# A change to a kernel

A Trainium2 kernel in Tile for eight cores. Each change is traced through the code before it is run; then its result is given, and at the end why.

## The inputs

From the reference program:

~~~python
kernel_name = 'mk_flamingo_gated_d1_seqx_r4_38a899'
~~~

The reference program's inputs, by name, type and shape, before any split over the cores:

~~~text
x: bfloat16 [8, 256, 256]
ctx_512: bfloat16 [8, 256, 128]
g_xattn: bfloat16 [1]
g_ffn: bfloat16 [1]
L0_xattn_Wq: bfloat16 [256, 256]
L0_xattn_bq: bfloat16 [256]
L0_xattn_Wk: bfloat16 [128, 256]
L0_xattn_bk: bfloat16 [256]
L0_xattn_Wv: bfloat16 [128, 256]
L0_xattn_bv: bfloat16 [256]
L0_xattn_Wo: bfloat16 [256, 256]
L0_xattn_bo: bfloat16 [256]
L0_ffn_w1: bfloat16 [8, 256, 704]
L0_ffn_w3: bfloat16 [8, 256, 704]
L0_ffn_w2: bfloat16 [8, 704, 256]
~~~

## The kernel

This version passes the check below.

~~~python
from concourse import bass, mybir
from concourse.libnrt import ArmIdentity, get_dma_mask_from_physical
BF = mybir.dt.bfloat16
F32 = mybir.dt.float32
ALU = mybir.AluOpType
ACT = mybir.ActivationFunctionType
AX = mybir.AxisListType
GROUPS = [list(range(8))]
EIGHT = ("core_a", "core_b", "hbm")
PLACE = {a.logical: a.pa for a in (ArmIdentity(k, n=128) for k in range(128))}
LIMIT = 78.0
F0 = (0, 384)
FN = (384, 320)
def split_mask(mask, n):
    engines = [k for k in range(16) if mask >> k & 1]
    return [sum(1 << k for k in engines[i::n]) for i in range(n)]
def input_shard_spec():
    return {
        "x": (EIGHT, None, None),
        "ctx_512": (EIGHT, None, None),
        "L0_ffn_w1": (EIGHT, None, None),
        "L0_ffn_w3": (EIGHT, None, None),
        "L0_ffn_w2": (EIGHT, None, None),
    }
def kernel(tc, ins, outs):
    nc = tc.nc
    with (
        tc.sbuf_pool(name="const", bufs=1) as cp,
        tc.sbuf_pool(name="work", bufs=2) as wp,
        tc.sbuf_pool(name="pt", bufs=8) as ptp,
        tc.psum_pool(name="ps_s", bufs=2) as pss,
        tc.psum_pool(name="ps_m", bufs=4) as psm,
    ):
        with tc.manual_schedule():
            body(tc, nc, ins, outs[0], cp, wp, ptp, pss, psm)
def body(tc, nc, ins, out, cp, wp, ptp, pss, psm):
    xcr = cp.tile([128, 2, 256], BF, name="xcr")
    x2r = cp.tile([128, 2, 256], BF, name="x2r")
    every = cp.tile([128, 2, 8, 256], BF, name="every")
    safe_all = cp.tile([16, 8, 4], BF, name="safe_all")
    xcr_x = cp.tile([128, 2, 256], BF, name="xcr_x")
    x2r_x = cp.tile([128, 2, 256], BF, name="x2r_x")
    every_x = cp.tile([128, 2, 8, 256], BF, name="every_x")
    brow = cp.tile([128, 2, 16, 32], BF, name="brow")
    nc.vector.memset(brow[:], 0.0)
    ones = cp.tile([128, 256], BF, name="ones")
    nc.vector.memset(ones[:], 1.0)
    zeros = cp.tile([128, 272], BF, name="zeros")
    nc.vector.memset(zeros[:], 0.0)
    wk_pad = cp.tile([128, 16, 32], BF, name="wk_pad")
    nc.vector.memset(wk_pad[:, :, 16:32], 0.0)
    wq_pad = cp.tile([128, 2, 16, 32], BF, name="wq_pad")
    nc.vector.memset(wq_pad[:, :, :, 16:32], 0.0)
    member = cp.tile([128, 4], BF, name="member")
    nc.vector.memset(member[:], 0.0)
    for j in range(4):
        nc.vector.memset(member[32 * j:32 * j + 32, j:j + 1], 1.0)
    bv_row = cp.tile([128, 256], BF, name="bv_row")
    nc.vector.memset(bv_row[:], 0.0)
    wo = cp.tile([128, 3, 256], BF, name="wo")
    nc.vector.memset(wo[:, 2, :], 0.0)
    v_aug = cp.tile([128, 2, 16, 17], BF, name="v_aug")
    nc.vector.memset(v_aug[:, :, :, 16:17], 1.0)
    x_sb = cp.tile([128, 2, 256], BF, name="x_sb")
    x_in = ins["x"][0, :, :].rearrange("(p t) d -> t p d", t=2)
    nc.sync.dma_start(out=x_sb[:, 0, :], in_=x_in[0])
    ctx_sb = cp.tile([128, 2, 128], BF, name="ctx_sb")
    nc.scalar.dma_start(out=ctx_sb[:], in_=ins["ctx_512"][0, :, :].rearrange("(p k) c -> p k c", k=2))
    wk_sb = cp.tile([128, 256], BF, name="wk_sb")
    nc.sync.dma_start(out=wk_sb[:], in_=ins["L0_xattn_Wk"][:, :])
    wq_sb = cp.tile([128, 2, 256], BF, name="wq_sb")
    nc.scalar.dma_start(out=wq_sb[:], in_=ins["L0_xattn_Wq"][:, :].rearrange("(k p) c -> p k c", p=128))
    nc.scalar.preload_act_table(ACT.Exp)
    nc.sync.dma_start(out=x_sb[:, 1, :], in_=x_in[1])
    wv_sb = cp.tile([128, 256], BF, name="wv_sb")
    nc.sync.dma_start(out=wv_sb[:], in_=ins["L0_xattn_Wv"][:, :])
    nc.sync.dma_start(out=bv_row[0:1, :], in_=ins["L0_xattn_bv"][:].unsqueeze(0))
    nc.sync.dma_start(out=wo[0:1, 2, :], in_=ins["L0_xattn_bo"][:].unsqueeze(0))
    nc.sync.dma_start(out=wo[:, 0:2, :], in_=ins["L0_xattn_Wo"][:, :].rearrange("(k p) o -> p k o", p=128))
    g_sb = cp.tile([128, 2], BF, name="g_sb")
    nc.sync.dma_start(out=g_sb[:, 0:1], in_=ins["g_xattn"][:].unsqueeze(0).partition_broadcast(128))
    nc.sync.dma_start(out=g_sb[:, 1:2], in_=ins["g_ffn"][:].unsqueeze(0).partition_broadcast(128))
    w1_sb = cp.tile([128, 2, 704], BF, name="w1_sb")
    w3_sb = cp.tile([128, 2, 704], BF, name="w3_sb")
    w2_sb = cp.tile([128, 6, 256], BF, name="w2_sb")
    nc.sync.dma_start(out=w1_sb[:], in_=ins["L0_ffn_w1"][0, :, :].rearrange("(k p) f -> p k f", p=128))
    nc.sync.dma_start(out=w3_sb[:], in_=ins["L0_ffn_w3"][0, :, :].rearrange("(k p) f -> p k f", p=128))
    nc.sync.dma_start(out=w2_sb[:, 0:5, :], in_=ins["L0_ffn_w2"][0, 0:640, :].rearrange("(k p) f -> p k f", p=128))
    nc.sync.dma_start(out=w2_sb[0:64, 5, :], in_=ins["L0_ffn_w2"][0, 640:704, :])
    mhalf = cp.tile([128, 1], F32, name="mhalf")
    nc.gpsimd.memset(mhalf[:], -0.5)
    for i, b in ((1, "L0_xattn_bk"), (0, "L0_xattn_bq")):
        nc.gpsimd.dma_start(out=brow[0:1, i, :, 0:16], in_=ins[b][:].unsqueeze(0).rearrange("o (h i) -> o h i", i=16))
    ident = cp.tile([128, 128], BF, name="ident")
    nc.gpsimd.affine_select(
        out=ident[:], in_=ones[:, 0:128], compare_op=ALU.is_equal, fill=0.0, base=0,
        pattern=[[-1, 128]], channel_multiplier=1,
    )
    tg = cp.tile([128, 2], F32, name="tg")
    warm = psm.tile([128, 256], F32, name="warm", tag="m")
    def warm_up(n):
        for _ in range(n):
            nc.tensor.matmul(warm[:], lhsT=ones[:, 0:128], rhs=ones[:], start=True, stop=True)
    def turn(src, dst, evac):
        n = src.shape[1] // 128
        ps = psm.tile([128, n, 128], BF, name="ps_t", tag="m")
        for k in range(n):
            nc.tensor.transpose(ps[:, k, :], src[:, k * 128:(k + 1) * 128], ident[:])
        evac(out=dst, in_=ps[:])
    def rstd(var, name, eps=1e-5):
        rs = wp.tile([128, 1], F32, name=name)
        nc.gpsimd.tensor_scalar(out=rs[:], in0=var, scalar1=eps, scalar2=None, op0=ALU.add)
        nc.gpsimd.tensor_tensor(out=rs[:], in0=rs[:], in1=mhalf[:], op=ALU.pow)
        return rs
    ctxT = cp.tile([128, 2, 128], BF, name="ctxT")
    kT = cp.tile([128, 4, 256], BF, name="kT")
    km = cp.tile([128, 4], F32, name="km")
    km4 = cp.tile([128, 4, 4], BF, name="km4")
    qTs = [cp.tile([128, 4, 128], BF, name=f"qT{t}") for t in range(2)]
    safes = [cp.tile([128, 1], F32, name=f"safe{g}") for g in range(4)]
    mvs = [cp.tile([128, 2], F32, name=f"mv{t}") for t in range(2)]
    xnTs = [cp.tile([128, 2, 128], BF, name=f"xnT{t}") for t in range(2)]
    wk_l = wk_pad[:].rearrange("p h i -> p (h i)")
    wq_l = wq_pad[:].rearrange("p k h i -> p k (h i)")
    b_l = brow[:].rearrange("p b h i -> p b (h i)")
    V, A = nc.vector.tensor_copy, nc.scalar.copy
    def stats(t):
        st = wp.tile([128, 6], F32, name="st")
        nc.vector.bn_stats(out=st[:], in_=x_sb[:, t, :])
        nc.vector.bn_aggr(out=mvs[t][:], in_=st[:])
        return rstd(mvs[t][:, 1:2], "rs")
    def normed(t, rs):
        xn = wp.tile([128, 256], BF, name="xn")
        nc.vector.tensor_scalar(out=xn[:], in0=x_sb[:, t, :], scalar1=mvs[t][:, 0:1], scalar2=rs[:], op0=ALU.subtract, op1=ALU.mult)
        return xn
    def bias(ps, b, c, n):
        nc.tensor.matmul(ps, lhsT=b_l[:, b, c * 128:(c + 1) * 128], rhs=ones[:, 0:n], start=True, stop=False)
    def idle(ps, n):
        for _ in range(n):
            nc.tensor.matmul(ps, lhsT=zeros[:, 0:128], rhs=ones[:, 0:ps.shape[1]], start=False, stop=False)
    def key(ps, c):
        nc.tensor.matmul(ps, lhsT=wk_l[:, c * 128:(c + 1) * 128], rhs=ctxT[:], start=False, stop=True)
    def query(ps, t, c):
        for k in range(2):
            nc.tensor.matmul(ps, lhsT=wq_l[:, k, c * 128:(c + 1) * 128], rhs=xnTs[t][:, k, :], start=False, stop=(k == 1))
    def bound_keys(c, n):
        nc.vector.tensor_reduce(out=km[:, c:c + n], in_=kT[:, c:c + n, :], axis=AX.X, op=ALU.max, apply_absolute_value=True)
        nc.gpsimd.tensor_tensor(
            out=km4[:, c:c + n, :], in0=km[:, c:c + n].unsqueeze(2).to_broadcast([128, n, 4]),
            in1=member[:].unsqueeze(1).to_broadcast([128, n, 4]), op=ALU.mult,
        )
    def largest(qm, src):
        nc.vector.tensor_reduce(out=qm, in_=src, axis=AX.X, op=ALU.max, apply_absolute_value=True)
    def bound(c2, qm, b_ps):
        pr = wp.tile([128, 2, 4], BF, name="pr")
        nc.vector.tensor_tensor(
            out=pr[:], in0=km4[:, 2 * c2:2 * c2 + 2, :], in1=qm[:].unsqueeze(2).to_broadcast([128, 2, 4]), op=ALU.mult,
        )
        nc.tensor.matmul(b_ps, lhsT=ones[:, 0:128], rhs=pr[:].rearrange("p c j -> p (c j)"), start=True, stop=True)
    def judge(g, b_ps, limit):
        ok = wp.tile([128, 8], F32, name="ok")
        nc.vector.tensor_scalar(
            out=ok[:], in0=b_ps, scalar1=limit, scalar2=None, op0=ALU.is_le, op1=ALU.min, accum_out=safes[g][:],
        )
    def queries(t, c2, extra=0):
        ps = psm.tile([128, 264], F32, name="q_ps", tag="m")
        for cc in range(2):
            q = ps[:, cc * 128:cc * 128 + 128]
            bias(q, 0, c2 * 2 + cc, 128)
            idle(q, extra)
            query(q, t, c2 * 2 + cc)
        return ps
    def largest_queries(ps):
        qm = wp.tile([128, 2], F32, name="qm")
        largest(qm[:], ps[:, 0:256].rearrange("p (c q) -> p c q", c=2))
        return qm
    def judge_queries(t, c2, ps):
        judge(2 * t + c2, ps[:, 256:264], 4.0 * LIMIT)
    def judge_queries(t, c2, ps):
        judge(2 * t + c2, ps[:, 256:264], 4.0 * LIMIT)
    def keep_queries(t, c2, ps, scale=1.0):
        nc.vector.tensor_scalar(
            out=qTs[t][:, c2 * 2:c2 * 2 + 2, :], in0=ps[:, 0:256].rearrange("p (c q) -> p c q", c=2),
            scalar1=scale, scalar2=0.25, op0=ALU.mult, op1=ALU.mult,
        )
    def values(extra=0):
        ps = psm.tile([128, 2, 256], F32, name="ps_v", tag="m")
        for k in range(2):
            nc.tensor.matmul(ps[:, k, :], lhsT=ctxT[:, k, :], rhs=wv_sb[:], start=True, stop=False)
            idle(ps[:, k, :], extra)
            nc.tensor.matmul(ps[:, k, :], lhsT=ones[:, 0:128], rhs=bv_row[:], start=False, stop=True)
        return ps
    def keep_values(ps):
        nc.vector.tensor_copy(out=v_aug[:, :, :, 0:16], in_=ps[:].rearrange("p k (h i) -> p k h i", i=16))
    pts = {}
    o_pss = {}
    ys = {}
    oTs = {}
    rls = {}
    def scores_in(n, shift=None):
        t, c2, jp = n // 4, n // 2 % 2, n % 2
        s_ps = pss.tile([128, 2, 2, 2, 128], F32, name="s_ps", tag="s")
        if shift is not None:
            for jj in range(2):
                j = jp * 2 + jj
                for cc in range(2):
                    nc.tensor.matmul(
                        s_ps[:, jj, cc, :, :], lhsT=minus[32 * j:32 * j + 16, :],
                        rhs=shift[32 * j:32 * j + 16, c2 * 2 + cc, :].unsqueeze(1).to_broadcast([16, 2, 128]),
                        start=(cc == 0), stop=False,
                    )
        for cc in range(2):
            for kc in range(2):
                for jj in range(2):
                    j, c = jp * 2 + jj, c2 * 2 + cc
                    nc.tensor.matmul(
                        s_ps[:, jj, cc, kc, :],
                        lhsT=kT[32 * j:32 * j + 16, c, kc * 128:(kc + 1) * 128],
                        rhs=qTs[t][32 * j:32 * j + 16, c, :],
                        start=(shift is None), stop=(shift is None or (cc == 1 and kc == 1)),
                    )
        return s_ps
    def scores_out(n, s_ps, shift=None):
        t, c2 = n // 4, n // 2 % 2
        pt = ptp.tile([128, 2, 2, 2, 128], BF, name="pt")
        if n < 6 and shift is None:
            nc.scalar.activation(out=pt[:], in_=s_ps[:], func=ACT.Exp, scale=safes[n // 2][:])
        else:
            nc.scalar.activation(out=pt[:], in_=s_ps[:], func=ACT.Exp)
        pts[n] = pt
    def scores(n, shift=None):
        scores_out(n, scores_in(n, shift), shift)
    def weighted(n, extra=0):
        t, c2, jp = n // 4, n // 2 % 2, n % 2
        if n % 4 == 0:
            o_pss[t] = psm.tile([128, 16, 17], F32, name="o_ps", tag="m")
        o_ps = o_pss[t]
        hs = slice(c2 * 8, c2 * 8 + 8)
        if jp == 0:
            nc.tensor.matmul(o_ps[:, hs, :], lhsT=zeros[:, 0:128], rhs=zeros[:, 0:136], start=True, stop=False)
        for _ in range(extra):
            nc.tensor.matmul(o_ps[:, hs, :], lhsT=zeros[:, 0:128], rhs=zeros[:, 0:136], start=False, stop=False)
        for jj in range(2):
            for cc in range(2):
                h = (c2 * 2 + cc) * 4 + jp * 2 + jj
                for kc in range(2):
                    nc.tensor.matmul(
                        o_ps[:, h, :], lhsT=pts[n][:, jj, cc, kc, :], rhs=v_aug[:, kc, h, :],
                        start=False, stop=(jp == 1 and jj == 1 and cc == 1 and kc == 1),
                    )
    def normalise(t, c2):
        hs = slice(c2 * 8, c2 * 8 + 8)
        o_ps = o_pss[t]
        if c2 == 0:
            oTs[t] = wp.tile([128, 2, 128], BF, name="oT")
            rls[t] = wp.tile([128, 16], F32, name="rl")
        rl = rls[t]
        nc.vector.reciprocal(out=rl[:, hs], in_=o_ps[:, hs, 16])
        on = wp.tile([128, 8, 16], BF, name="on")
        nc.vector.tensor_tensor(out=on[:], in0=o_ps[:, hs, 0:16], in1=rl[:, hs].unsqueeze(2).to_broadcast([128, 8, 16]), op=ALU.mult)
        turn(on[:].rearrange("p h i -> p (h i)"), oTs[t][:, c2:c2 + 1, :], V)
    def project_bias(t):
        ys[t] = psm.tile([128, 256], F32, name="y_ps", tag="m")
        nc.tensor.matmul(ys[t][:], lhsT=ones[:, 0:128], rhs=wo[:, 2, :], start=True, stop=False)
    def project(t, c2):
        nc.tensor.matmul(ys[t][:], lhsT=oTs[t][:, c2, :], rhs=wo[:, c2, :], start=False, stop=(c2 == 1))
    def send_x2(t, xc_to, x2_to, sems):
        x2 = wp.tile([128, 256], BF, name="x2")
        total = wp.tile([128, 1], F32, name="total")
        nc.vector.scalar_tensor_tensor(
            out=x2[:], in0=ys[t][:], scalar=tg[:, 0:1], in1=x_sb[:, t, :], op0=ALU.mult, op1=ALU.add, accum_out=total[:],
        )
        xc = wp.tile([128, 256], BF, name="xc")
        nc.vector.tensor_scalar(out=xc[:], in0=x2[:], scalar1=256.0, scalar2=total[:], op0=ALU.mult, op1=ALU.subtract)
        a = cc_.remote_dma_broadcast_einops(xc_to[:, t, :], xc[:], remote_sem=sems[0], rearrange="R (S i) d -> S (R i) d")
        b = cc_.remote_dma_broadcast_einops(x2_to[:, t, :], x2[:], remote_sem=sems[1], rearrange="R (S i) d -> S (R i) d")
        return a, b
    hs_sb = [cp.tile([128, 768], BF, name=f"h{t}") for t in range(2)]
    def ffn_in(xc, evac):
        sq = wp.tile([128, 256], BF, name="sq")
        var = wp.tile([128, 1], F32, name="var")
        nc.scalar.activation(out=sq[:], in_=xc, func=ACT.Square, scale=1.0 / 16.0, accum_out=var[:])
        rs = rstd(var[:], "rsf", 65536e-5)
        xT = wp.tile([128, 2, 128], BF, name="xTf")
        turn(xc, xT[:], evac)
        return rs, xT
    def gate(rs):
        scal = wp.tile([128, 1], F32, name="scal")
        nc.gpsimd.tensor_tensor(out=scal[:], in0=rs[:], in1=tg[:, 1:2], op=ALU.mult)
        return scal
    def ffn_up(w, xT, q):
        f0, n = F0[q], FN[q]
        if q == 0:
            p = pss.tile([128, 1024], F32, name="gu_ps", tag="s")
        else:
            p = psm.tile([128, 512], F32, name="gu_ps", tag="m")
        for k in range(2):
            nc.tensor.matmul(p[:, 0:n], lhsT=xT[:, k, :], rhs=w[:, k, f0:f0 + n], start=(k == 0), stop=(k == 1))
        return p
    def ffn_act(t, q, rs, g_ps, u_ps):
        f0, n = F0[q], FN[q]
        sg = wp.tile([128, 384], BF, name="sg")
        nc.scalar.activation(out=sg[:, 0:n], in_=g_ps[:, 0:n], func=ACT.Silu, scale=rs[:])
        nc.vector.tensor_tensor(out=hs_sb[t][:, f0:f0 + n], in0=sg[:, 0:n], in1=u_ps[:, 0:n], op=ALU.mult)
    def ffn_turn(t, q, hT, evac):
        turn(hs_sb[t][:, q * 384:(q + 1) * 384], hT[:, q * 3:q * 3 + 3, :], evac)
    def ffn_down(f_ps, hT, q):
        for f in range(q * 3, q * 3 + 3):
            nc.tensor.matmul(f_ps[:], lhsT=hT[:, f, :], rhs=w2_sb[:, f, :], start=(f == 0), stop=(f == 5))
    def ffn_out(x2, f_ps, scal):
        res = wp.tile([128, 256], BF, name="res")
        nc.vector.scalar_tensor_tensor(out=res[:], in0=f_ps[:], scalar=scal[:], in1=x2, op0=ALU.mult, op1=ALU.add)
        return res
    out_t = out[:, :, :].rearrange("b (p t) d -> t p b d", t=2)
    def send_home(t, res, sems):
        for arm in tc.SwitchCoreId([mybir.EngineType.Pool, mybir.EngineType.SP], n=128):
            me = arm.logical % 8
            first = arm.logical - me
            home = PLACE[first]
            assert all(PLACE[first + r].die_id == home.die_id for r in range(4))
            sem = sems[0] if me < 4 else sems[-1]
            cc_.remote_dma_fused([
                bass.RemoteDMATransfer(
                    dma_engine_mask=mask,
                    srcs=[res[b * 16:(b + 1) * 16, :]],
                    dsts=[bass.Dst(every[me * 16:(me + 1) * 16, t, b, :], rid=arm.pa.rid, pnc=home.pnc, write_sem=sem.sem)],
                )
                for b, mask in enumerate(split_mask(get_dma_mask_from_physical(arm.pa.phys, home.phys), 8))
            ])
            if me == 0:
                n = len(sems)
                for i in range(n):
                    lo, hi = i * 8 // n, (i + 1) * 8 // n
                    cc_.wait_inc(sems[i], sum(
                        get_dma_mask_from_physical(PLACE[first + r].phys, home.phys).bit_count() for r in range(lo, hi)
                    ), acquire=[every[lo * 16:hi * 16, t, :, :]])
                    nc.sync.dma_start(out=out_t[t][lo * 16:hi * 16], in_=every[lo * 16:hi * 16, t, :, :])
    warm_up(8)
    bn0 = wp.tile([128, 6], F32, name="bn")
    nc.vector.bn_stats(out=bn0[:], in_=x_sb[:, 0, :])
    nc.vector.bn_aggr(out=mvs[0][:], in_=bn0[:])
    rs0 = rstd(mvs[0][:, 1:2], "rs")
    turn(ctx_sb[:].rearrange("p k c -> p (k c)"), ctxT[:], A)
    nc.vector.tensor_copy(out=wk_pad[:, :, 0:16], in_=wk_sb[:].rearrange("p (h i) -> p h i", i=16))
    k0 = [pss.tile([128, 1024], F32, name="k0_ps", tag="s") for c in range(2)]
    for c in range(2):
        bias(k0[c][:, 0:256], 1, c, 256)
    for c in range(2):
        key(k0[c][:, 0:256], c)
        nc.scalar.copy(out=kT[:, c, :], in_=k0[c][:, 0:256])
    nc.vector.tensor_copy(out=wq_pad[:, :, :, 0:16], in_=wq_sb[:].rearrange("p k (h i) -> p k h i", i=16))
    xn0 = normed(0, rs0)
    bn1 = wp.tile([128, 6], F32, name="bn")
    nc.vector.bn_stats(out=bn1[:], in_=x_sb[:, 1, :])
    nc.vector.bn_aggr(out=mvs[1][:], in_=bn1[:])
    rs1 = rstd(mvs[1][:, 1:2], "rs")
    turn(xn0[:], xnTs[0][:], V)
    q00 = [psm.tile([128, 136], F32, name="q00_ps", tag="m") for c in range(2)]
    for c in range(2):
        bias(q00[c][:, 0:128], 0, c, 128)
    for c in range(2):
        query(q00[c][:, 0:128], 0, c)
    bound_keys(0, 2)
    qm00 = wp.tile([128, 2], F32, name="qm")
    for c in range(2):
        nc.scalar.mul(out=qTs[0][:, c, :], in_=q00[c][:, 0:128], mul=0.25)
        largest(qm00[:, c:c + 1], qTs[0][:, c, :])
    with tc.collective(replica_groups=GROUPS, shared_outs=[xcr[:], x2r[:], every[:], safe_all[:], xcr_x[:], x2r_x[:], every_x[:]], sems=14) as cc_:
        k1 = psm.tile([128, 2, 256], F32, name="k1_ps", tag="m")
        for c in range(2):
            bias(k1[:, c, :], 1, c + 2, 256)
            key(k1[:, c, :], c + 2)
        nc.scalar.copy(out=kT[:, 2:4, :], in_=k1[:])
        s0 = scores_in(0)
        q01 = queries(0, 1)
        bound(0, qm00, q00[1][:, 128:136])
        judge(0, q00[1][:, 128:136], LIMIT)
        scores_out(0, s0)
        qm01 = largest_queries(q01)
        bound_keys(2, 2)
        scores(1)
        keep_queries(0, 1, q01)
        v_ps = values(1)
        bound(1, qm01, q01[:, 256:264])
        xn1 = normed(1, rs1)
        judge_queries(0, 1, q01)
        turn(xn1[:], xnTs[1][:], V)
        keep_values(v_ps)
        scores(2)
        q10 = queries(1, 0, 2)
        keep_queries(1, 0, q10)
        qm10 = largest_queries(q10)
        scores(3)
        q11 = queries(1, 1, 2)
        bound(0, qm10, q10[:, 256:264])
        judge_queries(1, 0, q10)
        qm11 = largest_queries(q11)
        weighted(0, 4)
        scores(4)
        bound(1, qm11, q11[:, 256:264])
        judge_queries(1, 1, q11)
        keep_queries(1, 1, q11, safes[3][:])
        weighted(1, 4)
        nc.gpsimd.memset(w2_sb[64:128, 5, :], 0.0)
        safe4 = cp.tile([128, 4], BF, name="safe4")
        for g in range(4):
            nc.gpsimd.tensor_copy(out=safe4[:, g:g + 1], in_=safes[g][:])
        isafe = cc_.remote_dma_broadcast_einops(safe_all[:], safe4[0:16, :], remote_sem=cc_.sems[7], repeat="R p f -> S p R f")
        weighted(2, 4)
        nc.scalar.activation(out=tg[:], in_=g_sb[:], func=ACT.Tanh)
        scores(5)
        for t in range(2):
            nc.gpsimd.memset(hs_sb[t][:, 704:768], 0.0)
        weighted(3, 4)
        project_bias(0)
        normalise(0, 0)
        project(0, 0)
        scores(6)
        normalise(0, 1)
        weighted(4, 4)
        project(0, 1)
        scores(7)
        ia, ib = send_x2(0, xcr, x2r, cc_.sems[0:2])
        weighted(5, 4)
        project_bias(1)
        normalise(1, 0)
        weighted(6, 4)
        project(1, 0)
        weighted(7)
        nc.scalar.preload_act_table(ACT.Silu)
        cc_.wait_inc(cc_.sems[7], isafe, acquire=[safe_all[:]])
        cc_.wait_inc(cc_.sems[0], ia, acquire=[xcr[:, 0, :]])
        normalise(1, 1)
        rsA, xTA = ffn_in(xcr[:, 0, :], A)
        project(1, 1)
        ja, jb = send_x2(1, xcr, x2r, cc_.sems[2:4])
        gA0 = ffn_up(w1_sb, xTA, 0)
        uA0 = ffn_up(w3_sb, xTA, 0)
        gA1 = ffn_up(w1_sb, xTA, 1)
        uA1 = ffn_up(w3_sb, xTA, 1)
        scalA = gate(rsA)
        cc_.wait_inc(cc_.sems[1], ib, acquire=[x2r[:, 0, :]])
        unsafe = cp.tile([1, 1], mybir.dt.int32, name="unsafe")
        least = cp.tile([1, 1], F32, name="least")
        nc.vector.tensor_reduce(out=least[:], in_=safe_all[0:1, :, :].rearrange("p r f -> p (r f)"), axis=AX.X, op=ALU.min)
        nc.vector.tensor_scalar(out=unsafe[:], in0=least[:], scalar1=0.5, scalar2=None, op0=ALU.is_lt)
        ffn_act(0, 0, rsA, gA0, uA0)
        ffn_act(0, 1, rsA, gA1, uA1)
        cc_.wait_inc(cc_.sems[2], ja, acquire=[xcr[:, 1, :]])
        rsB, xTB = ffn_in(xcr[:, 1, :], V)
        hTA = wp.tile([128, 6, 128], BF, name="hT")
        ffn_turn(0, 0, hTA, A)
        ffn_turn(0, 1, hTA, V)
        gB0 = ffn_up(w1_sb, xTB, 0)
        uB0 = ffn_up(w3_sb, xTB, 0)
        gB1 = ffn_up(w1_sb, xTB, 1)
        fA = psm.tile([128, 256], F32, name="f_ps", tag="m")
        ffn_down(fA, hTA, 0)
        uB1 = ffn_up(w3_sb, xTB, 1)
        scalB = gate(rsB)
        ffn_act(1, 0, rsB, gB0, uB0)
        ffn_act(1, 1, rsB, gB1, uB1)
        hTB = wp.tile([128, 6, 128], BF, name="hT")
        ffn_turn(1, 0, hTB, A)
        ffn_down(fA, hTA, 1)
        ffn_turn(1, 1, hTB, V)
        resA = ffn_out(x2r[:, 0, :], fA, scalA)
        send_home(0, resA, [cc_.sems[4]])
        fB = psm.tile([128, 256], F32, name="f_ps", tag="m")
        ffn_down(fB, hTB, 0)
        ffn_down(fB, hTB, 1)
        cc_.wait_inc(cc_.sems[3], jb, acquire=[x2r[:, 1, :]])
        resB = ffn_out(x2r[:, 1, :], fB, scalB)
        send_home(1, resB, [cc_.sems[5], cc_.sems[6]])
        _, (flag,) = nc.values_load_multi_w_load_instructions(
            unsafe[:],
            engines=[mybir.EngineType.PE, mybir.EngineType.Activation, mybir.EngineType.DVE, mybir.EngineType.Pool, mybir.EngineType.SP],
            min_val=0, max_val=1,
        )
        with tc.If(flag > 0):
            minus = cp.tile([128, 128], BF, name="minus")
            nc.vector.memset(minus[:], -1.0)
            incs = []
            for t in range(2):
                mrep = wp.tile([128, 2, 2, 2, 2, 32], BF, name="mrep")
                nc.vector.memset(mrep[:], 0.0)
                for c2 in range(2):
                    for jp in range(2):
                        s_ps = pss.tile([128, 2, 2, 256], F32, name="sq_ps", tag="s")
                        for jj in range(2):
                            j = jp * 2 + jj
                            for cc in range(2):
                                nc.tensor.matmul(
                                    s_ps[:, jj, cc, :], lhsT=qTs[t][32 * j:32 * j + 16, c2 * 2 + cc, :],
                                    rhs=kT[32 * j:32 * j + 16, c2 * 2 + cc, :], start=True, stop=True,
                                )
                        m = wp.tile([128, 2, 2], F32, name="m")
                        nc.vector.tensor_reduce(out=m[:], in_=s_ps[:], axis=AX.X, op=ALU.max)
                        for cc in range(2):
                            nc.vector.tensor_scalar(
                                out=mrep[:, c2, cc, jp, :, 0:16], in0=m[:, :, cc].unsqueeze(2).to_broadcast([128, 2, 16]),
                                scalar1=1.0 / 16.0, scalar2=None, op0=ALU.mult,
                            )
                mT = wp.tile([128, 4, 128], BF, name="mT")
                turn(mrep[:].rearrange("p a b c d i -> p (a b c d i)"), mT[:], V)
                for n in range(4 * t, 4 * t + 4):
                    scores(n, mT)
                    weighted(n)
                project_bias(t)
                for c2 in range(2):
                    normalise(t, c2)
                    project(t, c2)
                incs.append(send_x2(t, xcr_x, x2r_x, cc_.sems[8 + 2 * t:10 + 2 * t]))
            for t in range(2):
                for k, r in enumerate((xcr_x, x2r_x)):
                    cc_.wait_inc(cc_.sems[8 + 2 * t + k], incs[t][k], acquire=[r[:, t, :]])
                rs, xT = ffn_in(xcr_x[:, t, :], V)
                scal = gate(rs)
                hT = wp.tile([128, 6, 128], BF, name="hT")
                f_ps = psm.tile([128, 256], F32, name="f_ps", tag="m")
                for q in range(2):
                    g_ps, u_ps = ffn_up(w1_sb, xT, q), ffn_up(w3_sb, xT, q)
                    ffn_act(t, q, rs, g_ps, u_ps)
                    ffn_turn(t, q, hT, V)
                for q in range(2):
                    ffn_down(f_ps, hT, q)
                res = ffn_out(x2r_x[:, t, :], f_ps, scal)
                inc = cc_.remote_dma_broadcast_einops(
                    every_x[:, t, :, :], res[:], remote_sem=cc_.sems[12 + t], repeat="R (b i) d -> S (R i) b d", sizes={"b": 8},
                )
                cc_.wait_inc(cc_.sems[12 + t], inc, acquire=[every_x[:, t, :, :]])
                nc.scalar.dma_start(out=out_t[t], in_=every_x[:, t, :, :])
~~~

## The check

Each version is built for the chip and then run in the instruction-level simulator with its race detector on. The run must end, and the outputs must be finite and agree with the reference within bounds. A version can fail by a data race, a semaphore race, a deadlock, NaN or inf, wrong values, a read of memory that it has not written, or a refusal by the build. The simulator fills memory that was never written with NaN and refuses most reads of bytes that still belong to an earlier tile. Tile gives a tile its slot at its first write; tiles of one tag take their slots in the order in which the code first writes them, while other ready work may be reordered; a deadlock over slots is found when the kernel is built. The race detector takes semaphore waits and drains, with what follows from them, as order. Queue order serves between TensorE's matmuls and transposes, except in the row-tile case below; on another engine it does not order a compute instruction's write after an earlier compute instruction's read, whatever the distance. It also counts as data races, when nothing orders them, two engines on one PSUM bank and 32-partition quadrant, reads included; two matmuls from different row tiles of one tiling mode into one bank and quadrant; and two Pool instructions in which different Q7 cores both read or both write the same 16 partitions, the cores being counted from each operand's start partition. A wait on an engine's compute instruction covers its earlier compute instructions. Most reads of SBUF or PSUM bytes last written under another tensor's name are refused, padding included.

## Change 1, to the kernel above

~~~diff
--- before.py
+++ after.py
@@ -101,12 +101,15 @@
     def warm_up(n):
         for _ in range(n):
             nc.tensor.matmul(warm[:], lhsT=ones[:, 0:128], rhs=ones[:], start=True, stop=True)
-    def turn(src, dst, evac):
+    def turn(src, dst, evac, wide=False):
         n = src.shape[1] // 128
-        ps = psm.tile([128, n, 128], BF, name="ps_t", tag="m")
+        if wide:
+            ps = pss.tile([128, 2048], BF, name="ps_t", tag="s")[:, 0:n * 128].rearrange("p (k c) -> p k c", k=n)
+        else:
+            ps = psm.tile([128, n, 128], BF, name="ps_t", tag="m")
         for k in range(n):
             nc.tensor.transpose(ps[:, k, :], src[:, k * 128:(k + 1) * 128], ident[:])
-        evac(out=dst, in_=ps[:])
+        evac(out=dst, in_=ps[:, :, :])
     def rstd(var, name, eps=1e-5):
         rs = wp.tile([128, 1], F32, name=name)
         nc.gpsimd.tensor_scalar(out=rs[:], in0=var, scalar1=eps, scalar2=None, op0=ALU.add)
@@ -230,10 +233,12 @@
         pts[n] = pt
     def scores(n, shift=None):
         scores_out(n, scores_in(n, shift), shift)
+    def open_sum(t):
+        o_pss[t] = psm.tile([128, 16, 17], F32, name="o_ps", tag="m")
     def weighted(n, extra=0):
         t, c2, jp = n // 4, n // 2 % 2, n % 2
-        if n % 4 == 0:
-            o_pss[t] = psm.tile([128, 16, 17], F32, name="o_ps", tag="m")
+        if t not in o_pss:
+            open_sum(t)
         o_ps = o_pss[t]
         hs = slice(c2 * 8, c2 * 8 + 8)
         if jp == 0:
@@ -248,7 +253,7 @@
                         o_ps[:, h, :], lhsT=pts[n][:, jj, cc, kc, :], rhs=v_aug[:, kc, h, :],
                         start=False, stop=(jp == 1 and jj == 1 and cc == 1 and kc == 1),
                     )
-    def normalise(t, c2):
+    def normalise(t, c2, wide=False):
         hs = slice(c2 * 8, c2 * 8 + 8)
         o_ps = o_pss[t]
         if c2 == 0:
@@ -258,7 +263,7 @@
         nc.vector.reciprocal(out=rl[:, hs], in_=o_ps[:, hs, 16])
         on = wp.tile([128, 8, 16], BF, name="on")
         nc.vector.tensor_tensor(out=on[:], in0=o_ps[:, hs, 0:16], in1=rl[:, hs].unsqueeze(2).to_broadcast([128, 8, 16]), op=ALU.mult)
-        turn(on[:].rearrange("p h i -> p (h i)"), oTs[t][:, c2:c2 + 1, :], V)
+        turn(on[:].rearrange("p h i -> p (h i)"), oTs[t][:, c2:c2 + 1, :], V, wide)
     def project_bias(t):
         ys[t] = psm.tile([128, 256], F32, name="y_ps", tag="m")
         nc.tensor.matmul(ys[t][:], lhsT=ones[:, 0:128], rhs=wo[:, 2, :], start=True, stop=False)
@@ -371,6 +376,7 @@
             bias(k1[:, c, :], 1, c + 2, 256)
             key(k1[:, c, :], c + 2)
         nc.scalar.copy(out=kT[:, 2:4, :], in_=k1[:])
+        nc.scalar.activation(out=tg[:], in_=g_sb[:], func=ACT.Tanh)
         s0 = scores_in(0)
         q01 = queries(0, 1)
         bound(0, qm00, q00[1][:, 128:136])
@@ -381,22 +387,26 @@
         scores(1)
         keep_queries(0, 1, q01)
         v_ps = values(1)
+        scores(2)
         bound(1, qm01, q01[:, 256:264])
         xn1 = normed(1, rs1)
         judge_queries(0, 1, q01)
         turn(xn1[:], xnTs[1][:], V)
         keep_values(v_ps)
-        scores(2)
-        q10 = queries(1, 0, 2)
+        scores(3)
+        q10 = queries(1, 0)
         keep_queries(1, 0, q10)
         qm10 = largest_queries(q10)
-        scores(3)
-        q11 = queries(1, 1, 2)
+        q11 = queries(1, 1)
+        s4 = scores_in(4)
         bound(0, qm10, q10[:, 256:264])
         judge_queries(1, 0, q10)
+        scores_out(4, s4)
         qm11 = largest_queries(q11)
+        open_sum(0)
+        open_sum(1)
         weighted(0, 4)
-        scores(4)
+        scores(5)
         bound(1, qm11, q11[:, 256:264])
         judge_queries(1, 1, q11)
         keep_queries(1, 1, q11, safes[3][:])
@@ -406,31 +416,29 @@
         for g in range(4):
             nc.gpsimd.tensor_copy(out=safe4[:, g:g + 1], in_=safes[g][:])
         isafe = cc_.remote_dma_broadcast_einops(safe_all[:], safe4[0:16, :], remote_sem=cc_.sems[7], repeat="R p f -> S p R f")
-        weighted(2, 4)
-        nc.scalar.activation(out=tg[:], in_=g_sb[:], func=ACT.Tanh)
-        scores(5)
+        weighted(2, 3)
+        scores(6)
         for t in range(2):
             nc.gpsimd.memset(hs_sb[t][:, 704:768], 0.0)
-        weighted(3, 4)
+        weighted(3, 3)
+        scores(7)
+        normalise(0, 0)
+        weighted(4, 4)
+        normalise(0, 1)
+        weighted(5, 3)
         project_bias(0)
-        normalise(0, 0)
         project(0, 0)
-        scores(6)
-        normalise(0, 1)
-        weighted(4, 4)
         project(0, 1)
-        scores(7)
         ia, ib = send_x2(0, xcr, x2r, cc_.sems[0:2])
-        weighted(5, 4)
-        project_bias(1)
-        normalise(1, 0)
-        weighted(6, 4)
-        project(1, 0)
+        weighted(6, 3)
+        normalise(1, 0, True)
         weighted(7)
         nc.scalar.preload_act_table(ACT.Silu)
         cc_.wait_inc(cc_.sems[7], isafe, acquire=[safe_all[:]])
         cc_.wait_inc(cc_.sems[0], ia, acquire=[xcr[:, 0, :]])
-        normalise(1, 1)
+        normalise(1, 1, True)
+        project_bias(1)
+        project(1, 0)
         rsA, xTA = ffn_in(xcr[:, 0, :], A)
         project(1, 1)
         ja, jb = send_x2(1, xcr, x2r, cc_.sems[2:4])
@@ -503,6 +511,7 @@
                             )
                 mT = wp.tile([128, 4, 128], BF, name="mT")
                 turn(mrep[:].rearrange("p a b c d i -> p (a b c d i)"), mT[:], V)
+                open_sum(t)
                 for n in range(4 * t, 4 * t + 4):
                     scores(n, mT)
                     weighted(n)
~~~

### Trace

1. Hunks in order.
 - `turn` gains `wide`. True takes a `pss` tile `[128, 2048]` BF (tag "s"), viewed as `[128, n, 128]`; the evacuation reads `ps[:, :, :]`.
 - `open_sum(t)` makes the `o_ps` tile (tag "m"); `weighted` calls it only when `t not in o_pss`.
 - `normalise` passes `wide` on.
 - The Tanh that fills `tg` moves up behind the copy into `kT[:, 2:4, :]`.
 - `scores(2)` moves ahead of `bound(1, qm01, ...)` and `judge_queries(0, 1, q01)`; `scores(3)` moves ahead of `queries(1, 0)`; the `extra=2` of two `queries` calls goes.
 - `scores(4)` is split into `scores_in(4)` and `scores_out(4, s4)` around the judge of group 2; `open_sum(0)` and `open_sum(1)` follow.
 - `scores(5)` to `scores(7)`, the `normalise`, `project_bias` and `project` calls move; some `extra` counts fall to 3.
 - The last hunk adds `open_sum(t)` in the fallback.

2. The wide tile. 2048 BF elements are 4096 bytes, the size of `s_ps` (`[128, 2, 2, 2, 128]` F32 = 1024 × 4). So the tag does not grow: two slots of two banks, plus four single-bank "m" slots, make eight banks. With n = 1 the view is `[128, 1, 128]`; the transpose writes columns 0..127 and the evacuation reads exactly those. The output keeps the input dtype, which the Trainium skill's PSUM page allows for transposes, and 128 two-byte elements starting on a word fill whole aligned words. For the narrow branch `ps[:, :, :]` equals `ps[:]`. This closes.

3. `open_sum` and slots. Does the early `open_sum(1)` hold a bank? No: a slot is given at the first write, and for t = 1 that is `weighted(4)`, through the start=True zero matmul with `jp == 0`. First writes of tag "m" around there run: `q11`, `o_ps`(0), the transpose of `normalise(0, 0)`, `o_ps`(1), the transpose of `normalise(0, 1)`, `y_ps`(0), `y_ps`(1), then the transpose of `ffn_in`. At `y_ps`(0) the first transpose tile has been evacuated by V and `o_ps`(0) has had its last read in `normalise(0, 1)`, so slots are free. At `y_ps`(1), `o_ps`(1) is finished because `normalise(1, 1, True)` precedes `project_bias(1)`. No cycle appears.

4. Fallback. `o_pss` already holds 0 and 1 from the main path, so `weighted` would otherwise reuse finished tiles there; the added `open_sum(t)` gives each t a new one before `scores(n, mT)` and `weighted(n)`. Closed by that line.

5. Tanh. `tg` is written from `g_sb`, whose two DMAs are issued long before. Its first reader is `send_x2(0, ...)` with `scalar=tg[:, 0:1]`, later in the code. On the skill's table-set list exp and tanh share `exp_and_others`. Values are unaffected.

6. The moved scores, by operand. `scores_out` with n < 6 and no shift runs `scale=safes[n // 2][:]`. The writers of `safes[g]` are the `accum_out=safes[g][:]` of `judge`, with g = 2·t + c2 through `judge_queries`. In new code order:
 - `judge(0, ...)` writes `safes[0]`; `scores_out(0, s0)` and `scores(1)` read `safes[0]`. Good.
 - `scores(2)`: n // 2 = 1, so it reads `safes[1]`.
 - After that come `bound(1, qm01, ...)`, `normed(1, rs1)` and `judge_queries(0, 1, q01)`, which is `judge(1, ...)`, the writer of `safes[1]`.
 Does anything write `safes[1]` earlier? The tile comes from `safes = [cp.tile([128, 1], F32, name=f"safe{g}") for g in range(4)]`, with no memset. Of the judges, `judge(0)` writes index 0, `judge_queries(1, 0)` index 2, `judge_queries(1, 1)` index 3. Nothing fills index 1 before `scores(2)`. In the old order `scores(2)` stood behind `keep_values`, after that judge.

7. Could the tracker turn this into a wait on the later write? The dependencies come from the order in which accesses are traced: a read traced before the write gets no read-after-write edge; the later write becomes a write after that read. So on every schedule the Exp of n = 2 takes its per-partition scale from four bytes that nobody has written. The tile has not even had its first write, so no slot has been given to it. In the simulator such bytes are NaN; with a NaN scale `pts[2]` would be NaN and would reach `o_ps` through `weighted(2, 3)`. The read itself comes first.

8. The rest of the scales. `scores(3)` also reads `safes[1]`, but after `judge_queries(0, 1, q01)`. `scores_out(4, s4)` reads `safes[2]`, and `judge_queries(1, 0, q10)` stands directly before it. `scores(5)` reads `safes[2]` too. `scores(6)` and `scores(7)` use no scale; their `qTs[1][:, 2:4, :]` comes from `keep_queries(1, 1, q11, safes[3][:])`, behind `judge_queries(1, 1, q11)`. Only n = 2 is out of order.

9. Other operands. `scores_in(4)` needs `qTs[1][:, 0:2, :]`, written by `keep_queries(1, 0, q10)` earlier, and `kT[:, 0:2, :]`. `scores(2)` needs `qTs[0][:, 2:4, :]`, from `keep_queries(0, 1, q01)`, and `kT[:, 2:4, :]`. `weighted(0, 4)` needs `v_aug`, filled by `keep_values(v_ps)` before. `project(0, 0)` after `normalise(0, 1)` reads `oTs[0]` columns already written; `project(1, 0)` follows `project_bias(1)`. The dropped `idle` matmuls only added zero. `bound(1, qm01, ...)` uses a "qm" slot of two before `qm10` and `qm11` are both made. These close.

10. Weighing. The wide transposes, the slots and the fallback hold up. The one fault is certain on every schedule: `scores(2)` uses `safes[1]` before `judge_queries(0, 1, q01)` writes it. The expected failure is a read of memory never written, met before any NaN could be noticed downstream.

Verdict before the run: it reads memory that it has not written, or goes out of bounds (chance of passing: 3 in 100).

### Result

The version read memory that it had not written, or went out of bounds.

~~~text
concourse.bass_interp.WorkerFailure: Worker process crashed during simulation: 1 (exit code 1), 2 (exit code 1), 3 (exit code 1), 4 (exit code 1), 5 (exit code 1), 6 (exit code 1), 7 (exit code 1), 8 (exit code 1)
Worker 1 raised RuntimeError: Attempt to read data for sbuf tensor safe1_180 (id: 41) accessed memory that's uninitialized
(The other workers' errors are in this exception's `raised`, and on stderr.)
~~~

## Trying a fix

Steps 6 and 7 found it: `safe1_180` is `safes[1]`, read as `scale=safes[n // 2][:]` in `scores(2)` before `judge_queries(0, 1, q01)` writes it. A repair must put only that Exp behind the judge; `scores_in(2)` can stay early, as `scores_in(4)` does. No other scale is early.

~~~diff
--- before.py
+++ after.py
@@ -388,8 +388,9 @@
         keep_queries(0, 1, q01)
         v_ps = values(1)
-        scores(2)
+        s2 = scores_in(2)
         bound(1, qm01, q01[:, 256:264])
         xn1 = normed(1, rs1)
         judge_queries(0, 1, q01)
+        scores_out(2, s2)
         turn(xn1[:], xnTs[1][:], V)
         keep_values(v_ps)
~~~

The Exp of n = 2 is now traced after the `accum_out` write of `safes[1]`, so it waits for it. `s2` takes the "s" slot that `scores_out(0, s0)` frees, and it is read before `scores(3)` and `scores_in(4)` ask for slots, so two slots suffice. `bound` and the judge need only `q01`, `km4` and `qm01`, none of which waits on `s2`. What remains is a second fault hidden later, in the wide transposes or the moved projections; none shows in the code. Chance of passing: 88 in 100.

The patched version passed the check.

The run confirms that the check passes with the Exp of n = 2 behind its judge; the patched version was not run on a chip. The patch cures the fault: the activation now waits for the write of its scale. It gives up only the Exp's place ahead of that judge and keeps `scores_in(2)` early. The moved Tanh, the wide transposes and the `open_sum` calls passed together; none was tested alone.

## Why change 1 failed

The deciding rule is the check's stated one, a refusal to read memory not written, together with the order in which the code traces the accesses. In the passing kernel `scores(2)` stood behind `judge_queries(0, 1, q01)` and `keep_values(v_ps)`. On a chip (not run) the Exp would likewise read its scale before the judge writes it, so it would use leftover bytes as multiplier and could give wrong weights.

The trace in hindsight. The forecast before the first run was right, and steps 6 and 7 decided it.

The result settles the question of step 7, whether the tracker would wait for the later write: it does not. The patched version, which differs only in the split of `scores(2)`, shows that the slot order, the wide transposes and the moved Tanh hold together in the simulator. The runs do not show whether the fallback of step 4 was entered.

To carry over. When a call is moved earlier, check each operand that its instructions read, per-partition scales included, for a writer that still precedes it. If only one of its instructions reads a late operand, the call can be split and the rest can stay early.
